# A change to a kernel

A Trainium2 kernel in raw Bass. Each change is traced through the code before it is run; then its result is given, and at the end why.

## The inputs

From the reference program:

~~~python
kernel_name = 'mk_flamingo_gated_d1_seqx_r2_3cc987'
~~~

The reference program's inputs, by name, type and shape:

~~~text
x: float32 [8, 512, 1024]
ctx_2048: float32 [8, 512, 1024]
g_xattn: float32 [1]
g_ffn: float32 [1]
L0_xattn_time_decay: float32 [1024]
L0_xattn_time_first: float32 [1024]
L0_ffn_w1: float32 [4096, 1024]
L0_ffn_b1: float32 [4096]
L0_ffn_w2: float32 [1024, 4096]
L0_ffn_b2: float32 [1024]
~~~

## The kernel

This version passes the check below. Parts that the changes do not touch are left out, as marked.

~~~python
import concourse.bass as bass
from concourse import mybir
from contextlib import ExitStack
F32 = mybir.dt.float32
BF16 = mybir.dt.bfloat16
ALU = mybir.AluOpType
ACT = mybir.ActivationFunctionType
AX = mybir.AxisListType.X
RMAX = bass.bass_isa.ReduceOp.max
class Chain:
    def __init__(self, eng, sem):
        self.eng, self.sem, self.base, self.n = eng, sem, 0, 0
    def __call__(self, ins):
        ins.then_inc(self.sem, 1)
        self.n += 1
        self.eng.wait_ge(self.sem, self.base + self.n)
    def enter(self, per_turn, turn):
        self.start = self.base + self.n
        self.base, self.n, self.per = self.start + per_turn * turn, 0, per_turn
    def leave(self, turns):
        assert self.n == self.per, (self.n, self.per)
        self.base, self.n = self.start + self.per * turns, 0
class Lagged(Chain):
    synced = 0
    def slot(self):
        if self.n - 1 > self.synced:
            self.eng.wait_ge(self.sem, self.base + self.n - 1)
        return self.n % 2
    def count(self, ins):
        ins.then_inc(self.sem, 1)
        self.n += 1
    def sync(self):
        self.eng.wait_ge(self.sem, self.base + self.n)
        self.synced = self.n
    def enter(self, per_turn, turn):
        super().enter(per_turn, turn)
        self.synced = 0
    def leave(self, turns):
        super().leave(turns)
        self.synced = 0
def ge(eng, sem, value):
    if not isinstance(value, int) or value > 0:
        eng.wait_ge(sem, value)
def flamingo_wkv_ffn(nc, x, ctx, g_xattn, g_ffn, time_decay, time_first, w1, b1, w2, b2, out):
    NB, T, D = x.shape
    I = w1.shape[0]
    P = 128
    NT = T // P
    NC = D // P
    NI = I // P
    HALF = D // 2
    CH = NC // 2
    NTB = NB
    G0 = 4
    NQ = NI // G0
    GT = 1024
    NG = NB * T // GT
    TB2 = 256
    NB2 = NB * T // TB2
    QMAX, QEPS, LNEPS = 127.0, 1e-8, 1e-5
    MAGIC = 12582912.0
    SHIFT, UCAP = 40.0, 87.0
    h_dram = nc.dram_tensor("h_spill", (NB2, P, NI, TB2), F32).ap()
    x2_dram = nc.dram_tensor("x2_spill", (NB, T, D), F32).ap()
    sw2_dram = nc.dram_tensor("sw2_row", (NC, P), F32).ap()
    def batch_view(t, b):
        return t[bass.ds(b, 1)].rearrange("o (t p) c -> p (o t) c", p=P)
    with ExitStack() as es:
        def sb(name, shape, dt):
            return es.enter_context(nc.sbuf_tensor(name, shape, dt))
        def sem(name):
            return es.enter_context(nc.semaphore(name))
        XS = NT * D
        A_W = 16384
        arena = sb("arena", [P, A_W + NB * XS], F32)
        def words(at, n):
            return arena[:, at:at + n]
        def x_at(b):
            return arena[:, bass.ds(A_W + b * XS, XS)].rearrange("p (t c) -> p t c", t=NT)
        V = [words(i * 2048, 2048).rearrange("p (t c) -> p t c", t=NT) for i in range(4)]
        EK = [words(8192 + i * 2048, 2048).rearrange("p (t c) -> p t c", t=NT) for i in range(2)]
        S_W = T + 2
        STATE = words(12288, 2 * S_W).rearrange("p (a s) -> p a s", a=2)
        ND = [words(13320 + i * 1024, 1024).rearrange("p (a s) -> p a s", a=2) for i in range(2)]
        Z = words(15368, T)
        def xqT(tb):
            return arena[:, bass.ds(tb * 2048, 2048)].bitcast(BF16).rearrange("p (c s) -> p c s", c=NC)
        HQ = [words(i * 4096, 4096).bitcast(BF16).rearrange("p (i s) -> p i s", i=NI) for i in range(2)]
        W1F0 = [words(i * D, D) for i in range(G0)]
        W1B0 = [words(8192 + i * 512, 512).bitcast(BF16) for i in range(G0)]
        X = [A_W + b * XS for b in range(NB)]
        ROWS = words(X[6] + 2048, P)
        W2T = words(X[0], 4 * XS).bitcast(BF16).rearrange("p (i h) -> p i h", i=NI)
        W1F = [words(X[4] + i * D, D) for i in range(2)]
        W1B = [words(X[4] + 2048 + i * 512, 512).bitcast(BF16) for i in range(2)]
        W1S = [words(a, 512).bitcast(BF16).rearrange("p (c i) -> p c i", c=NC)
               for a in (X[4] + 3072, X[4] + 3584, X[6], X[6] + 512)]
        W2F = words(X[5], I)
        HF = [words(X[4] + i * 2048, 2048) for i in range(4)]
        W2B = [words(X[6] + 1024 + i * 512, 512).bitcast(BF16) for i in range(2)]
        SROW = words(X[6] + 2048, D)
        BROW = words(X[6] + 3072, D)
        HST = [words(X[7] + i * GT, GT) for i in range(4)]
        X2B = [words(X[7] + i * D, D) for i in range(2)]
        T2B = [words(X[7] + (2 + i) * D, D) for i in range(2)]
        def h_ramp(tb):
            return arena[:, bass.ds(A_W - 2048 + tb * XS, 2048)].rearrange("p (i s) -> p i s", i=G0)
        w1T0 = sb("w1T0", [P, G0, NC, P], BF16)
        qb = sb("qb", [P, 2, D], BF16)
        identf = sb("identf", [P, P], F32)
        identb = sb("identb", [P, P], BF16)
        hmax = sb("hmax", [P, G0 * NTB + (NI - G0) * NG], F32)
        nm, ss, lv, rstd, rt, kb = (sb(n, [P, 2 * NT], F32) for n in
                                        ("nm", "ss", "lv", "rstd", "rt", "kb"))
        bns = sb("bns", [P, NT, 12], F32)
        bnm = sb("bnm", [P, NT, 2], F32)
        NTT = NB * NT
        nm2, ss2, mx2, rs2, tq2, qs, qo = (sb(n, [P, NTT], F32) for n in
                                           ("nm2", "ss2", "mx2", "rs2", "tq2", "qs", "qo"))
        cols = sb("cols", [P, 2 * NC + NI], F32)
        td, tf_, b1c = cols[:, 0:NC], cols[:, NC:2 * NC], cols[:, 2 * NC:2 * NC + NI]
        am1, sw1, iw1, sc1 = (sb(n, [P, 2 * G0], F32) for n in ("am1", "sw1", "iw1", "sc1"))
        am2, sw2 = (sb(n, [P, NC], F32) for n in ("am2", "sw2"))
        dec, eu, lsc, lbi = (sb(n, [P, NC], F32) for n in ("dec", "eu", "lsc", "lbi"))
        one = sb("one", [P, 24], F32)
        g2, tg = one[:, 0:2], one[:, 2:4]
        eps_c, magic_c = one[:, 4:5], one[:, 5:6]
        amr, ams, y0, y1, y2c, isx, sx = (one[:, i:i + 1] for i in range(6, 13))
        hmr, hms, sh, ish, tsh, iw2 = (one[:, i:i + 1] for i in range(13, 19))
        psum = es.enter_context(nc.psum_tensor("psum", [P, 8, 512], F32))
        def bank(k):
            return psum[:, k, :]
        def bank_t(k):
            return psum[:, k, :].bitcast(BF16).rearrange("p (c i) -> p c i", c=NC)
        SQ = psum[:, 6:8, :]
        SQ_LAST = (SQ, psum[:, 4:6, :])
        ident_f, ident_ok = sem("ident_f"), sem("ident_ok")
        const_ld, rows_zero, rows_T, w1a_ld = sem("const_ld"), sem("rows_zero"), sem("rows_T"), sem("w1a_ld")
        g_ld = sem("g_ld")
        x0_ld = [sem(f"x0_ld{t}") for t in range(NT)]
        x_ld = [sem(f"x_ld{i}") for i in range(2)]
        v_ld = [sem(f"v_ld{i}") for i in range(4)]
        tanh_ok, memset_ok, const_dve, const_ok = sem("tanh_ok"), sem("memset_ok"), sem("const_dve"), sem("const_ok")
        w1a_inv, w1a_b, w1a_t, w1_ready = sem("w1a_inv"), sem("w1a_b"), sem("w1a_t"), sem("w1_ready")
        bn_ready, x_r0, x_coef = sem("bn_ready"), sem("x_r0"), sem("x_coef")
        ek_ready, ekv_ready, ekv_dve = sem("ek_ready"), sem("ekv_ready"), sem("ekv_dve")
        bn2_ready = sem("bn2_ready")
        kv_T, scans, nd_ready, recip, y_ready, y_T, z_ready, x2_dve, x2_pool = (
            sem(n) for n in ("kv_T", "scans", "nd_ready", "recip", "y_ready", "y_T", "z_ready", "x2_dve", "x2_pool"))
        x2_sq, x2_max = sem("x2_sq"), sem("x2_max")
        x2_st, x2_st7 = sem("x2_st"), sem("x2_st7")
        v2_ready, r2_ready, am_ready, amr_ready, ylog_ready, q_coef = (
            sem(n) for n in ("v2_ready", "r2_ready", "am_ready", "amr_ready", "ylog_ready", "q_coef"))
        xn_ready, qb_ready, xq_T, xq_ready = (sem(n) for n in ("xn_ready", "qb_ready", "xq_T", "xq_ready"))
        mm1, gelu, h_max = sem("mm1"), sem("gelu"), sem("h_max")
        h_st = [sem(f"h_st{i}") for i in range(4)]
        w1_ld = [sem(f"w1_ld{i}") for i in range(2)]
        w1_inv, w1_b, w1_T = sem("w1_inv"), sem("w1_b"), sem("w1_T")
        w2_ld = sem("w2_ld")
        w2_inv, w2_b, w2_T, w2_ready = (sem(n) for n in ("w2_inv", "w2_b", "w2_T", "w2_ready"))
        sw2_st, srow_ld, brow_ld = sem("sw2_st"), sem("srow_ld"), sem("brow_ld")
        hm_ready, hmr_ready, h_coef, srow_ok, brow_ok = (
            sem(n) for n in ("hm_ready", "hmr_ready", "h_coef", "srow_ok", "brow_ok"))
        hf_ld = [sem(f"hf_ld{i}") for i in range(4)]
        hn_ready, hq_ready, mm2 = (sem(n) for n in ("hn_ready", "hq_ready", "mm2"))
        x2b_ld = [sem(f"x2b_ld{i}") for i in range(2)]
        x2b_ok, o_ready = sem("x2b_ok"), sem("o_ready")
        o_st = [sem(f"o_st{i}") for i in range(2)]
        dve_own, act_own = sem("dve_own"), sem("act_own")
        act_stat, pool_own = sem("act_stat"), sem("pool_own")
        act_steps, pool_steps, dve_steps = sem("act_steps"), sem("pool_steps"), sem("dve_steps")
        RAMP_GELU = G0 * NTB
        LAST = NB - 1
        EKV_DVE = (2, 3)
        SHARED = (1, 5, 6)
        def dve_chunks(b, c):
            return (NC - len(SHARED)) * b + c + 1 - sum(m <= c for m in SHARED)
        def pool_chunks(b, c):
            return len(SHARED) * b + sum(m <= c for m in SHARED)
        def wait_x2(eng, b, c):
            eng.wait_ge(x2_dve, dve_chunks(b, c))
            eng.wait_ge(x2_pool, pool_chunks(b, c))
        X_BN = {0: (0, 1), 1: (2,), 2: (3,)}
        X2_SUM, X2_SQUARE = {2: (0, 1), 3: (2,), 6: (3,)}, {3: 0, 4: 1, 5: 2, 6: 3}
        AHEAD = 2 * NT
        with nc.Block() as block:
            @block.sync
            def _(sp):
                def load_x(b, par):
                    sp.dma_start(x_at(b), batch_view(x, b)).then_inc(x_ld[par], 16)
                    load_v(b, par)
                def load_v(b, par):
                    for hf in range(2):
                        sp.dma_start(V[2 * par + hf], batch_view(ctx, b)[:, :, hf * HALF:(hf + 1) * HALF]
                                     ).then_inc(v_ld[2 * par + hf], 16)
                def load_x0(t):
                    sp.dma_start(x_at(0)[:, t, :], x[0, t * P:(t + 1) * P, :]).then_inc(x0_ld[t], 16)
                load_x0(0)
                for i, g in enumerate((g_xattn, g_ffn)):
                    sp.dma_start(g2[:, i:i + 1], g.rearrange("(a n) -> a n", a=1).to_broadcast([P, 1])
                                 ).then_inc(g_ld, 16)
                for t in range(1, NT):
                    load_x0(t)
                sp.wait_ge(rows_zero, 1)
                sp.dma_start(ROWS[0:NC, :], time_decay.rearrange("(c p) -> c p", p=P)).then_inc(const_ld, 16)
                sp.dma_start(ROWS[NC:2 * NC, :], time_first.rearrange("(c p) -> c p", p=P)).then_inc(const_ld, 16)
                sp.dma_start(ROWS[2 * NC:2 * NC + NI, :], b1.rearrange("(i p) -> i p", p=P)).then_inc(const_ld, 16)
                load_v(0, 0)
                load_x(1, 1)
                def store_x2(b, done):
                    wait_x2(sp, b, NC - 1)
                    sp.dma_start(batch_view(x2_dram, b), x_at(b)).then_inc(done, 16)
                def next_load(b, par):
                    sp.wait_ge(kv_T, NC * (b + 1))
                    load_x(b + 2, par)
                next_load(0, 0)
                with sp.Fori(0, 2) as it:
                    for k in range(2):
                        b = 2 * it + 1 + k
                        store_x2(b - 1, x2_st)
                        next_load(b, (1 + k) % 2)
                store_x2(4, x2_st)
                next_load(5, 1)
                store_x2(5, x2_st)
                sp.wait_ge(kv_T, NC * LAST)
                for i in range(G0):
                    sp.dma_start(W1F0[i], w1[i * P:(i + 1) * P, :]).then_inc(w1a_ld, 16)
                store_x2(6, x2_st)
                store_x2(7, x2_st7)
                def store_ramp(tb, k):
                    sp.wait_ge(gelu, G0 * (tb + 1))
                    for i in range(G0):
                        sp.dma_start(h_dram[bass.ds(2 * tb, 2), :, i, :].rearrange("t p s -> p t s"),
                                     h_ramp(tb)[:, i, :].rearrange("p (t s) -> p t s", t=2)
                                     ).then_inc(h_st[k], 16)
                for tb in range(NTB - 1):
                    store_ramp(tb, tb % 4)
                    if tb == 4:
                        for m in (4, 5):
                            sp.dma_start(W1F[m % 2], w1[m * P:(m + 1) * P, :]).then_inc(w1_ld[m % 2], 16)
                sp.wait_ge(w1_b, 1)
                sp.dma_start(W1F[0], w1[6 * P:7 * P, :]).then_inc(w1_ld[0], 16)
                sp.wait_ge(h_st[2], 2 * 16 * G0)
                sp.wait_ge(h_max, G0 * (NTB - 1))
                sp.dma_start(W2F, w2[0:P, :]).then_inc(w2_ld, 16)
                store_ramp(7, 3)
                def turn_dma(q, jj, last):
                    j = G0 * q + jj
                    if not last or jj == 0:
                        sp.wait_ge(w1_b, j - 2)
                        sp.dma_start(W1F[(jj + 3) % 2], w1[bass.ds((j + 3) * P, P), :]
                                     ).then_inc(w1_ld[(jj + 3) % 2], 16)
                    for tg in range(NG):
                        g = NG * (j - G0) + tg
                        sp.wait_ge(gelu, RAMP_GELU + g + 1)
                        sp.dma_start(h_dram[4 * tg:4 * tg + 4, :, bass.ds(j, 1), :].rearrange("t p o s -> p t (o s)"),
                                     HST[tg].rearrange("p (t s) -> p t s", t=4)).then_inc(h_st[tg], 16)
                        if tg == 2 and jj == (1 if last else 3):
                            sp.wait_ge(w2_b, 4 * q)
                            sp.dma_start(W2F, w2[bass.ds(q * P, P), :]).then_inc(w2_ld, 16)
                        if last and jj == G0 - 1 and tg == 1:
                            sp.wait_ge(w2_inv, NC)
                            sp.dma_start(sw2_dram.rearrange("c p -> p c"), sw2[:, :],
                                         allow_slow_non_contiguous=True).then_inc(sw2_st, 16)
                            for s in h_st:
                                sp.wait_ge(s, 2 * 16 * G0 + 16 * (NI - 8 - G0))
                            sp.wait_ge(w1_T, NI - G0)
                            sp.wait_ge(mm1, RAMP_GELU + NG * (NI - 2 - G0))
                            load_h_part(0, 0)
                            load_h_part(0, 1)
                        if last and jj == G0 - 1 and tg == 2:
                            sp.wait_ge(w2_b, 4 * NC)
                            load_h_part(0, 2)
                def load_h_part(B, k):
                    sp.dma_start(HF[k].rearrange("p (i s) -> p i s", i=8),
                                 h_dram[bass.ds(B, 1), :, 8 * k:8 * k + 8, :].rearrange("o p i s -> p (o i) s")
                                 ).then_inc(hf_ld[k], 16)
                with sp.Fori(1, NQ - 1) as q:
                    for jj in range(G0):
                        turn_dma(q, jj, False)
                sp.wait_ge(h_st[3], 2 * 16 * G0)
                sp.wait_ge(h_max, G0 * NTB)
                sp.dma_start(BROW, b2.rearrange("(a n) -> a n", a=1).to_broadcast([P, D])
                             ).then_inc(brow_ld, 16)
                for jj in range(G0):
                    turn_dma(NQ - 1, jj, True)
                for s in h_st:
                    sp.wait_ge(s, 2 * 16 * G0 + 16 * (NI - G0))
                load_h_part(0, 3)
                sp.wait_ge(sw2_st, 16)
                sp.dma_start(SROW, sw2_dram.rearrange("(a c) p -> a (c p)", a=1).to_broadcast([P, D])
                             ).then_inc(srow_ld, 16)
                sp.wait_ge(x2_st, 16 * 7)
                sp.wait_ge(x2_st7, 16)
                sp.wait_ge(h_max, RAMP_GELU + NG * (NI - G0))
                def load_h(B):
                    for k in range(4):
                        sp.wait_ge(hq_ready, 4 * (B - 1) + k + 1)
                        load_h_part(B, k)
                def x2_rows(t, B):
                    return t.rearrange("b s c -> (b s) c")[bass.ds(B * TB2, TB2), :]
                def load_x2(B, tt):
                    if not isinstance(B, int) or B > 0:
                        sp.wait_ge(o_st[tt], 16 * B)
                    sp.dma_start(X2B[tt], x2_rows(x2_dram, B)[tt * P:(tt + 1) * P, :]).then_inc(x2b_ld[tt], 16)
                def store_o(B, tt):
                    sp.wait_ge(o_ready, 2 * B + tt + 1)
                    sp.dma_start(x2_rows(out, B)[tt * P:(tt + 1) * P, :], X2B[tt]).then_inc(o_st[tt], 16)
                for tt in range(2):
                    load_x2(0, tt)
                load_h(1)
                with sp.Fori(1, NB2 - 1) as B:
                    load_h(B + 1)
                    for tt in range(2):
                        store_o(B - 1, tt)
                        load_x2(B, tt)
                for tt in range(2):
                    store_o(NB2 - 2, tt)
                    load_x2(NB2 - 1, tt)
                for tt in range(2):
                    store_o(NB2 - 1, tt)
                for tt in range(2):
                    sp.wait_ge(o_st[tt], 16 * NB2)
            @block.gpsimd
            def _(pool):
                nc.gpsimd.memset(ROWS, 0.0).then_inc(rows_zero, 1)
                nc.gpsimd.memset(identf[:, :], 0.0).then_inc(ident_f, 1)
                pool.wait_ge(ident_f, 1)
                nc.gpsimd.affine_select(out=identf[:, :], in_=identf[:, :], compare_op=ALU.not_equal, fill=1.0,
                                        base=0, pattern=[[-1, P]], channel_multiplier=1).then_inc(ident_f, 1)
# ... lines 331 to 333 left out
                def round_weights(dst, src, inv, done):
                    own(nc.gpsimd.tensor_scalar(src, src, inv, MAGIC, ALU.mult, ALU.add))
                    pool.sem_inc(pool_steps, 1)
                    nc.gpsimd.tensor_scalar(dst, src, 1.0, -MAGIC, ALU.mult, ALU.add).then_inc(done, 1)
                def link(ins):
                    own(ins)
                    pool.sem_inc(pool_steps, 1)
                def x_coefs(b, par):
                    c = slice(NT * par, NT * par + NT)
                    r_, v_, t_ = rstd[:, c], rt[:, c], lv[:, c]
                    pool.wait_ge(x_r0, b + 1)
                    pool.sem_inc(pool_steps, 1)
                    link(nc.gpsimd.tensor_scalar(v_, ss[:, c], 1.0 / D, LNEPS, ALU.mult, ALU.add))
                    link(nc.gpsimd.tensor_tensor(t_, r_, r_, ALU.mult))
                    link(nc.gpsimd.tensor_tensor(t_, t_, v_, ALU.mult))
                    link(nc.gpsimd.tensor_scalar(t_, t_, -0.5, 1.5, ALU.mult, ALU.add))
                    link(nc.gpsimd.tensor_tensor(r_, r_, t_, ALU.mult))
                    link(nc.gpsimd.tensor_tensor(kb[:, c], nm[:, c], r_, ALU.mult))
                    nc.gpsimd.tensor_scalar(kb[:, c], kb[:, c], 1.0, -SHIFT, ALU.mult, ALU.add).then_inc(x_coef, 1)
                POOL_LINKS = 6
                def ekv(b, gen, par, hf, tiles):
                    pool.wait_ge(v_ld[2 * par + hf], 16 * gen)
                    for t in tiles:
                        pool.wait_ge(ek_ready, NC * b + NT * hf + t + 1)
                        v = V[2 * par + hf][:, t, :]
                        nc.gpsimd.tensor_tensor(v, v, EK[hf][:, t, :], ALU.mult).then_inc(ekv_ready, 1)
                def divide(n, s):
                    pool.wait_ge(recip, n + 1)
                    nd = ND[s % 2]
                    nc.gpsimd.tensor_tensor(nd[:, 0, :], nd[:, 0, :], nd[:, 1, :], ALU.mult).then_inc(y_ready, 1)
                def residual(b, c):
                    pool.wait_ge(z_ready, pool_chunks(b, c))
                    pool.sem_inc(pool_steps, 1)
                    xs = x_at(b)[:, :, c * P:(c + 1) * P]
                    nc.gpsimd.tensor_tensor(xs, xs, Z.rearrange("p (t c) -> p t c", t=NT), ALU.add
                                            ).then_inc(x2_pool, 1)
                def batch(b, gen, gen_next, par, last):
                    for s in range(NC):
                        if s >= 2 and s - 2 in SHARED:
                            residual(b, s - 2)
                        elif s + NC - 2 in SHARED and not (isinstance(b, int) and b == 0):
                            residual(b - 1, s + NC - 2)
                        if s < 2:
# ... lines 377 to 381 left out
                        divide(NC * b + s, s)
                        if s == 3 and not last:
                            x_coefs(b + 1, 1 - par)
                        if last and s >= CH:
                            i = s - CH
                            pool.wait_ge(w1a_inv, i + 1)
                            pool.wait_ge(kv_T, NC * LAST + CH)
                            round_weights(W1B0[i], W1F0[i], iw1[:, i:i + 1], w1a_b)
                x_coefs(0, 0)
                ekv(0, 1, 0, 0, (0, 1))
                batch(0, 1, 1, 0, False)
                with pool.Fori(0, (NB - 2) // 2) as it:
                    own.enter(2 * POOL_LINKS, it)
                    batch(2 * it + 1, it + 1, it + 2, 1, False)
                    batch(2 * it + 2, it + 2, it + 2, 0, False)
                own.leave((NB - 2) // 2)
                batch(LAST, NB // 2, None, 1, True)
                for c in (NC - 2, NC - 1):
                    if c in SHARED:
                        residual(LAST, c)
                pool.wait_ge(am_ready, 1)
                nc.gpsimd.partition_all_reduce(ams, amr, P, RMAX).then_inc(amr_ready, 1)
                def round_w1(m, slot, k):
                    pool.wait_ge(w1_inv, m + 1)
                    ge(pool, w1_T, m - 1)
                    pool.sem_inc(pool_steps, 1)
                    round_weights(W1B[slot], W1F[slot], iw1[:, G0 + k:G0 + k + 1], w1_b)
                def round_w2(u, r, slot, k):
                    pool.wait_ge(w2_inv, r + 1)
                    ge(pool, w2_T, u - 1)
                    pool.sem_inc(pool_steps, 1)
                    round_weights(W2B[slot], W2F[:, k * D:(k + 1) * D], iw2, w2_b)
                pool.wait_ge(h_st[1], 2 * 16 * G0)
                pool.wait_ge(h_max, 6 * G0)
                round_w1(0, 0, 0)
                round_w1(1, 1, 1)
                def turn_pool(q, jj, last):
                    if not last or jj < 2:
                        round_w1(G0 * (q - 1) + jj + 2, jj % 2, (jj + 2) % G0)
                    if last:
                        for u in (2 * jj, 2 * jj + 1):
                            round_w2(G0 * (q - 1) + u, q - 1 + u // 4, u % 2, u % 4)
                    else:
                        round_w2(G0 * (q - 1) + jj, q - 1, jj % 2, jj)
                for jj in range(G0):
                    turn_pool(1, jj, False)
                with pool.Fori(2, NQ - 1) as q:
                    own.enter(2 * G0, q - 2)
                    for jj in range(G0):
                        turn_pool(q, jj, False)
                own.leave(NQ - 3)
                for jj in range(G0):
                    turn_pool(NQ - 1, jj, True)
                pool.wait_ge(hm_ready, 1)
                nc.gpsimd.partition_all_reduce(hms, hmr, P, RMAX).then_inc(hmr_ready, 1)
                def add_bias(B, tt):
                    pool.wait_ge(x2b_ld[tt], 16 * (B + 1))
                    nc.gpsimd.tensor_tensor(X2B[tt], X2B[tt], BROW, ALU.add).then_inc(x2b_ok, 1)
                pool.wait_ge(brow_ok, 1)
                with pool.Fori(0, NB2) as B:
                    for tt in range(2):
                        add_bias(B, tt)
            @block.scalar
            def _(act):
                own = Chain(act, act_own)
                stat = Lagged(act, act_stat)
                def apart():
                    act.sem_inc(act_steps, 1)
                def x_rsqrt(b, par):
                    c = slice(NT * par, NT * par + NT)
                    act.wait_ge(bn_ready, b + 1)
                    own(nc.scalar.activation(lv[:, c], ss[:, c], ACT.Ln, scale=1.0 / D, bias=eps_c))
                    nc.scalar.activation(rstd[:, c], lv[:, c], ACT.Exp, scale=-0.5).then_inc(x_r0, 1)
                def exp_k(b, par, hf, tiles):
                    act.wait_ge(x_coef, b + 1)
                    ge(act, kv_T, NC * (b - 1) + CH * (hf + 1))
                    apart()
                    for t in tiles:
                        c = NT * par + t
                        nc.scalar.activation(EK[hf][:, t, :], x_at(b)[:, t, hf * HALF:(hf + 1) * HALF], ACT.Exp,
                                             scale=rstd[:, c:c + 1], bias=kb[:, c:c + 1]).then_inc(ek_ready, 1)
                def x2_sums(b, tiles):
                    wait_x2(act, b, NC - 1)
                    for t in tiles:
                        k = stat.slot()
                        apart()
                        stat.count(nc.scalar.activation(qb[:, k, :], x_at(b)[:, t, :], ACT.Identity, scale=-1.0 / D,
                                                        accum_out=nm2[:, bass.ds(NT * b + t, 1)]))
                def x2_square(b, t):
                    stat.sync()
                    if t:
                        act.wait_ge(x2_max, NT * b + t)
                    apart()
                    nc.scalar.activation(SQ, x_at(b)[:, t, :].rearrange("p (a s) -> p a s", a=2), ACT.Square,
                                         bias=nm2[:, bass.ds(NT * b + t, 1)],
                                         accum_out=ss2[:, bass.ds(NT * b + t, 1)]).then_inc(x2_sq, 1)
                def scale_y(b, c):
                    act.wait_ge(y_T, NC * b + c + 1)
                    ge(act, x2_pool, pool_chunks(b, c) - 1)
                    nc.scalar.activation(Z, bank(4 + c % 2), ACT.Identity, scale=tg[:, 0:1]).then_inc(z_ready, 1)
                def reciprocal(n, s):
                    den = ND[s % 2][:, 1, :]
                    act.wait_ge(nd_ready, n + 1)
                    own(nc.scalar.activation(den, den, ACT.Ln, scale=lsc[:, s:s + 1]))
                    nc.scalar.activation(den, den, ACT.Exp, scale=-1.0, bias=lbi[:, s:s + 1]).then_inc(recip, 1)
                def batch(b, par, first, last):
                    for s in range(NC):
                        if s >= 2 and s - 2 in SHARED:
                            scale_y(b, s - 2)
                        elif s + NC - 2 in SHARED and not first:
                            scale_y(b - 1, s + NC - 2)
                        reciprocal(NC * b + s, s)
                        if s == 0:
                            exp_k(b, par, 1, (2, 3))
                        if not last:
                            if s == 3:
                                x_rsqrt(b + 1, 1 - par)
                            if s in (4, 5):
                                exp_k(b + 1, 1 - par, 0, (2 * s - 8, 2 * s - 7))
                            if s == 7:
                                exp_k(b + 1, 1 - par, 1, (0, 1))
                        if s in X2_SUM and not first:
                            x2_sums(b - 1, X2_SUM[s])
                        if s in X2_SQUARE and not first:
                            x2_square(b - 1, X2_SQUARE[s])
                act.wait_ge(g_ld, 32)
                nc.scalar.activation(tg, g2, ACT.Tanh).then_inc(tanh_ok, 1)
                nc.scalar.preload_act_table_set("natural_log_exp_and_others")
                act.wait_ge(memset_ok, 1)
                x_rsqrt(0, 0)
                act.wait_ge(const_dve, 1)
                own(nc.scalar.activation(dec[:, :], td[:, :], ACT.Exp))
                nc.scalar.activation(dec[:, :], dec[:, :], ACT.Exp, scale=-1.0).then_inc(const_ok, 1)
                nc.scalar.activation(eu[:, :], tf_[:, :], ACT.Exp).then_inc(const_ok, 1)
                own(nc.scalar.activation(lsc[:, :], lbi[:, :], ACT.Exp))
                exp_k(0, 0, 0, range(NT))
                exp_k(0, 0, 1, (0, 1))
                batch(0, 0, True, False)
                with act.Fori(0, (NB - 2) // 2) as it:
                    own.enter(2 * (NC + 1), it)
                    stat.enter(2 * NT, it)
                    batch(2 * it + 1, 1, False, False)
                    batch(2 * it + 2, 0, False, False)
                own.leave((NB - 2) // 2)
                stat.leave((NB - 2) // 2)
                batch(LAST, 1, False, True)
                for c in (NC - 2, NC - 1):
                    if c in SHARED:
                        scale_y(LAST, c)
                x2_sums(LAST, (0,))
                stat.sync()
                for t in range(NT):
                    c = NT * LAST + t
                    if t == 1:
                        act.wait_ge(bn2_ready, 1)
                    if t >= 2:
                        act.wait_ge(x2_max, c - 1)
                    nc.scalar.activation(SQ_LAST[t % 2], x_at(LAST)[:, t, :].rearrange("p (a s) -> p a s", a=2),
                                         ACT.Square, bias=nm2[:, c:c + 1], accum_out=ss2[:, c:c + 1]
                                         ).then_inc(x2_sq, 1)
                act.wait_ge(v2_ready, 1)
                own(nc.scalar.activation(rs2[:, :], tq2[:, :], ACT.Ln))
                nc.scalar.activation(rs2[:, :], rs2[:, :], ACT.Exp, scale=-0.5).then_inc(r2_ready, 1)
                act.wait_ge(amr_ready, 2)
                own(nc.scalar.activation(y0, ams, ACT.Ln))
                nc.scalar.activation(y0, y0, ACT.Exp, scale=-0.5).then_inc(ylog_ready, 1)
                def normalise(k):
                    xt = arena[:, bass.ds(A_W + k * D, D)]
                    nc.scalar.activation(xt, xt, ACT.Identity, scale=qs[:, bass.ds(k, 1)], bias=qo[:, bass.ds(k, 1)]
                                         ).then_inc(xn_ready, 1)
                def ramp_gelu(tb, i):
                    act.wait_ge(mm1, G0 * tb + i + 1)
                    apart()
                    nc.scalar.activation(h_ramp(tb)[:, i, :], bank(i), ACT.Gelu, scale=sc1[:, i:i + 1],
                                         bias=b1c[:, i:i + 1]).then_inc(gelu, 1)
                act.wait_ge(x2_st, 16 * 7)
                act.wait_ge(x2_st7, 16)
                act.wait_ge(q_coef, 1)
                for k in range(AHEAD):
                    normalise(k)
                act.wait_ge(q_coef, 2)
                with act.Fori(0, NTB - 2) as tb:
                    for i in range(G0):
                        ramp_gelu(tb, i)
                        normalise(NT * tb + i + AHEAD)
                for tb in (NTB - 2, NTB - 1):
                    for i in range(G0):
                        ramp_gelu(tb, i)
                        if NT * tb + i + AHEAD < NTT:
                            normalise(NT * tb + i + AHEAD)
                def group_gelu(q, jj, tg):
                    j = G0 * q + jj
                    g = NG * (j - G0) + tg
                    act.wait_ge(mm1, RAMP_GELU + g + 1)
                    act.wait_ge(h_st[tg], 2 * 16 * G0 + 16 * (j - G0))
                    act.wait_ge(h_max, RAMP_GELU + g - 3)
                    apart()
                    nc.scalar.activation(HST[tg].rearrange("p (a s) -> p a s", a=2),
                                         psum[:, 2 * (tg % 2):2 * (tg % 2) + 2, :], ACT.Gelu,
                                         scale=sc1[:, G0 + jj:G0 + jj + 1], bias=b1c[:, bass.ds(j, 1)]).then_inc(gelu, 1)
                with act.Fori(1, NQ) as q:
                    for jj in range(G0):
                        for g in range(NG):
                            group_gelu(q, jj, g)
                def scale_h(B, quarters):
                    for k in quarters:
                        act.wait_ge(hf_ld[k], 16 * (B + 1))
                        nc.scalar.activation(HF[k], HF[k], ACT.Identity, scale=ish, bias=magic_c).then_inc(hn_ready, 1)
                act.wait_ge(h_coef, 1)
                scale_h(0, range(1, 4))
                with act.Fori(1, NB2) as B:
                    scale_h(B, range(4))
            @block.vector
            def _(dve):
                own = Chain(dve, dve_own)
                def scan(n, s):
                    kv = psum[:, 2 * (s % 2):2 * (s % 2) + 2, :]
                    dve.wait_ge(kv_T, n + 1)
                    ge(dve, nd_ready, n)
                    nc.vector.tensor_copy(STATE[:, :, 0:1], kv[:, :, 0:1]).then_inc(scans, 1)
                    for a in range(2):
                        nc.vector.tensor_tensor_scan(out=STATE[:, a, 1:T + 1], data0=dec[:, s:s + 1].to_broadcast([P, T]),
                                                     data1=kv[:, a, :], initial=0.0, op0=ALU.mult, op1=ALU.add
                                                     ).then_inc(scans, 1)
                    dve.wait_ge(scans, 3 * n + 3)
                    ge(dve, y_T, n - 1)
                    nc.vector.scalar_tensor_tensor(out=ND[s % 2], in0=kv, scalar=eu[:, s:s + 1],
                                                   in1=STATE[:, :, 0:T], op0=ALU.mult, op1=ALU.add
                                                   ).then_inc(nd_ready, 1)
                def residual(b, n, s):
                    dve.wait_ge(y_T, n + 1)
                    xs = x_at(b)[:, :, s * P:(s + 1) * P]
                    nc.vector.scalar_tensor_tensor(out=xs, in0=bank(4 + s % 2).rearrange("p (t c) -> p t c", t=NT),
                                                   scalar=tg[:, 0:1], in1=xs, op0=ALU.mult, op1=ALU.add
                                                   ).then_inc(x2_dve, 1)
                def newton(r, v, t):
                    own(nc.vector.tensor_tensor(t, r, r, ALU.mult))
                    own(nc.vector.tensor_tensor(t, t, v, ALU.mult))
                    own(nc.vector.tensor_scalar(t, t, -0.5, 1.5, ALU.mult, ALU.add))
                    own(nc.vector.tensor_tensor(r, r, t, ALU.mult))
                def bn_half(b, t, a):
                    return nc.vector.bn_stats(bns[:, t, 6 * a:6 * a + 6], x_at(b)[:, t, a * HALF:(a + 1) * HALF])
                def bn_join(tiles):
                    dve.sem_inc(dve_steps, 1)
                    for t in tiles:
                        last_bn = nc.vector.bn_aggr(bnm[:, t, :], bns[:, t, :])
                    own(last_bn)
                def x_bn(b, gen, par, t):
                    if gen is None:
                        dve.wait_ge(x0_ld[t], 16)
                    else:
                        dve.wait_ge(x_ld[par], 16 * gen)
                    bn_half(b, t, 0)
                    return bn_half(b, t, 1)
                def x_moments(last_bn, par):
                    own(last_bn)
                    bn_join(range(NT))
                    c = slice(NT * par, NT * par + NT)
                    own(nc.vector.tensor_scalar(nm[:, c], bnm[:, :, 0], -1.0, None, ALU.mult))
                    nc.vector.tensor_scalar(ss[:, c], bnm[:, :, 1], float(D), None, ALU.mult
                                            ).then_inc(bn_ready, 1)
                X_LINKS = 3
                X2_BN = range(1, NT)
                def x2_bn(a):
                    wait_x2(dve, LAST, CH * (a + 1) - 1)
                    for t in X2_BN:
                        last_bn = bn_half(LAST, t, a)
                    if a:
                        own(last_bn)
                        bn_join(X2_BN)
                        nc.vector.tensor_scalar(nm2[:, NT * LAST + 1:NTT], bnm[:, 1:NT, 0], -1.0, None, ALU.mult
                                                ).then_inc(bn2_ready, 1)
                def w_scales(am, sw, inv):
                    own(nc.vector.tensor_scalar(sw, am, 1.0 / QMAX, QEPS, ALU.mult, ALU.max))
                    dve.sem_inc(dve_steps, 1)
                    return nc.vector.reciprocal(inv, sw)
                def prep_w1a(i):
                    dve.wait_ge(w1a_ld, 16 * G0)
                    own(nc.vector.tensor_reduce(am1[:, i:i + 1], W1F0[i], axis=AX, op=ALU.max,
                                                apply_absolute_value=True))
                    w_scales(am1[:, i:i + 1], sw1[:, i:i + 1], iw1[:, i:i + 1]).then_inc(w1a_inv, 1)
                def evict_w1a(i):
                    dve.wait_ge(w1a_t, i + 1)
                    nc.vector.tensor_copy(w1T0[:, i], bank_t(i)).then_inc(w1_ready, 1)
                def x2_largest(b, t):
                    dve.wait_ge(x2_sq, NT * b + t + 1)
                    nc.vector.tensor_reduce(mx2[:, bass.ds(NT * b + t, 1)], SQ, axis=mybir.AxisListType.XY, op=ALU.max
                                            ).then_inc(x2_max, 1)
                def batch(b, gen_next, par, first, last):
                    for s in range(NC):
                        n = NC * b + s
                        scan(n, s)
                        if s >= 2 and s - 2 not in SHARED:
                            residual(b, n - 2, s - 2)
                        elif s < 2 and s + NC - 2 not in SHARED and not first:
                            residual(b - 1, n - 2, s + NC - 2)
                        if s in X_BN and not last:
                            for t in X_BN[s]:
                                last_bn = x_bn(b + 1, gen_next, 1 - par, t)
                            if t == NT - 1:
                                x_moments(last_bn, 1 - par)
                        if last and 1 <= s <= G0:
                            prep_w1a(s - 1)
                        if s >= 4 and not first:
                            x2_largest(b - 1, s - 4)
                        if last and s == CH + 2:
                            x2_bn(0)
                own(nc.vector.memset(eps_c, LNEPS))
                own(nc.vector.memset(STATE[:, :, :], 0.0))
                nc.vector.memset(magic_c, MAGIC).then_inc(memset_ok, 1)
                for t in range(NT):
                    last_bn = x_bn(0, None, 0, t)
# ... lines 694 to 713 left out
                N = NC * NB
                for c in (NC - 2, NC - 1):
                    if c not in SHARED:
                        residual(LAST, N - NC + c, c)
                x2_bn(1)
                for t in range(NT):
                    dve.wait_ge(x2_sq, NT * LAST + t + 1)
                    nc.vector.tensor_reduce(mx2[:, NT * LAST + t:NT * LAST + t + 1], SQ_LAST[t % 2],
                                            axis=mybir.AxisListType.XY, op=ALU.max).then_inc(x2_max, 1)
                nc.vector.tensor_scalar(tq2[:, :], ss2[:, :], 1.0 / D, LNEPS, ALU.mult, ALU.add).then_inc(v2_ready, 1)
                dve.wait_ge(v2_ready, 1)
                dve.wait_ge(x2_max, NTT)
                own(nc.vector.reciprocal(qo[:, :], tq2[:, :]))
                own(nc.vector.tensor_tensor(qo[:, :], qo[:, :], mx2[:, :], ALU.mult))
# ... lines 728 to 742 left out
                def round_x(k, t):
                    dve.wait_ge(xn_ready, k + 1)
                    ge(dve, xq_T, k - 1)
                    tb_x = arena[:, bass.ds(A_W + k * D, D)]
                    nc.vector.tensor_scalar(qb[:, t % 2, :], tb_x, MAGIC, -MAGIC, ALU.add, ALU.add).then_inc(qb_ready, 1)
                def evict_x(tb, t):
                    dve.wait_ge(xq_T, NT * tb + t + 1)
                    nc.vector.tensor_copy(xqT(tb)[:, :, t * P:(t + 1) * P], bank_t(4 + t)).then_inc(xq_ready, 1)
                def ramp_max(tb, i):
                    c = G0 * tb + i
                    dve.wait_ge(gelu, c + 1)
                    nc.vector.tensor_reduce(hmax[:, bass.ds(c, 1)], h_ramp(tb)[:, i, :], axis=AX, op=ALU.max,
                                            apply_absolute_value=True).then_inc(h_max, 1)
                def prep_w1(m, slot, k, gen):
                    col = G0 + k
                    dve.wait_ge(w1_ld[slot], 16 * gen)
                    own(nc.vector.tensor_reduce(am1[:, col:col + 1], W1F[slot], axis=AX, op=ALU.max,
                                                apply_absolute_value=True))
                    own(w_scales(am1[:, col:col + 1], sw1[:, col:col + 1], iw1[:, col:col + 1]))
                    nc.vector.tensor_scalar(sc1[:, col:col + 1], sw1[:, col:col + 1], sx, None, ALU.mult).then_inc(w1_inv, 1)
# ... lines 763 to 798 left out
                def evict_w1(m, slot):
                    dve.wait_ge(w1_T, m + 1)
                    nc.vector.tensor_copy(W1S[slot], bank_t(6 + slot % 2)).then_inc(w1_ready, 1)
                def prep_w2(r):
                    dve.wait_ge(w2_ld, 16 * (r + 1))
                    c = bass.ds(r, 1)
                    own(nc.vector.tensor_reduce(am2[:, c], W2F, axis=AX, op=ALU.max, apply_absolute_value=True))
                    w_scales_last = w_scales(am2[:, c], sw2[:, c], iw2)
                    w_scales_last.then_inc(w2_inv, 1)
                W2_LINKS = 2
                def evict_w2(u, r, k):
                    dve.wait_ge(w2_T, u + 1)
                    nc.vector.tensor_copy(W2T[:, 8 * k:8 * k + 8, bass.ds(r * P, P)], bank_t(4 + k % 2)).then_inc(w2_ready, 1)
# ... lines 812 to 817 left out
                def group_max(q, jj, tg_):
                    g = NG * (G0 * (q - 1) + jj) + tg_
                    dve.wait_ge(gelu, RAMP_GELU + g + 1)
                    nc.vector.tensor_reduce(hmax[:, bass.ds(RAMP_GELU + g, 1)], HST[tg_], axis=AX, op=ALU.max,
                                            apply_absolute_value=True).then_inc(h_max, 1)
# ... lines 823 to 858 left out
                def round_h(B, k, par):
                    dve.wait_ge(hn_ready, 4 * B + k)
                    if not isinstance(B, int) or B >= 2:
                        dve.wait_ge(mm2, 2 * (B - 1))
                    nc.vector.tensor_scalar(HQ[par][:, 8 * k:8 * k + 8, :],
                                            HF[k].rearrange("p (i s) -> p i s", i=8), -MAGIC, None, ALU.add
                                            ).then_inc(hq_ready, 1)
                def finish(B, tt):
                    dve.wait_ge(mm2, 2 * B + tt + 1)
                    own(nc.vector.tensor_tensor(T2B[tt].rearrange("p (a s) -> p a s", a=2),
                                                psum[:, 2 * tt:2 * tt + 2, :],
                                                SROW.rearrange("p (a s) -> p a s", a=2), ALU.mult))
                    dve.wait_ge(x2b_ok, 2 * B + tt + 1)
                    nc.vector.tensor_tensor(X2B[tt], X2B[tt], T2B[tt], ALU.add).then_inc(o_ready, 1)
# ... lines 873 to 885 left out
                with dve.Fori(0, (NB2 - 2) // 2) as it:
                    own.enter(4, it)
                    for par in range(2):
                        B = 2 * it + 2 + par
# ... lines 890 to 897 left out
            def _(pe):
                def transposes(dst, src, n, ident):
                    for i in range(n):
                        last = nc.tensor.transpose(dst(i), src(i), ident)
                    return last
# ... lines 903 to 905 left out
                def kv_transpose(b, par, c):
                    n, hf, cc = NC * b + c, c // CH, c % CH
                    if cc == 0:
                        pe.wait_ge(ekv_ready, NC * b + NT * (hf + 1) - len(EKV_DVE))
                    ge(pe, nd_ready, n - 1)
                    for a, src in enumerate((V[2 * par + hf], EK[hf])):
                        last = transposes(lambda t: bank(2 * (c % 2) + a)[:, t * P:(t + 1) * P],
                                          lambda t: src[:, t, cc * P:(cc + 1) * P], NT, identf[:, :])
                    last.then_inc(kv_T, 1)
                def y_transpose(b, s):
                    pe.wait_ge(y_ready, NC * b + s + 1)
                    bb, c = (b, s - 2) if s >= 2 else (b - 1, s + NC - 2)
                    if not isinstance(bb, int) or bb >= 0:
                        if c in SHARED:
                            pe.wait_ge(z_ready, pool_chunks(bb, c))
                        else:
                            pe.wait_ge(x2_dve, dve_chunks(bb, c))
                    transposes(lambda t: bank(4 + s % 2)[:, t * P:(t + 1) * P],
                               lambda t: ND[s % 2][:, 0, t * P:(t + 1) * P], NT, identf[:, :]).then_inc(y_T, 1)
                def batch(b, par, first, last):
                    for s in range(NC):
                        if s < NC - 1:
                            kv_transpose(b, par, s + 1)
                        elif not last:
                            kv_transpose(b + 1, 1 - par, 0)
                        if s:
                            y_transpose(b, s - 1)
                        elif not first:
                            y_transpose(b - 1, NC - 1)
# ... lines 935 to 947 left out
                def xq_transpose(k, t):
                    pe.wait_ge(qb_ready, k + 1)
                    ge(pe, xq_ready, k - 3)
                    transposes(lambda c: bank_t(4 + t)[:, c, :], lambda c: qb[:, t % 2, c * P:(c + 1) * P], NC,
                               identb[:, :]).then_inc(xq_T, 1)
                def w1_transpose(m, slot):
                    pe.wait_ge(w1_b, m + 1)
                    pe.wait_ge(w1_ready, G0 + m - 1)
                    transposes(lambda c: bank_t(6 + slot)[:, c, :], lambda c: W1B[slot][:, c * P:(c + 1) * P], NC,
                               identb[:, :]).then_inc(w1_T, 1)
                def ramp_product(tb, i):
                    ge(pe, gelu, G0 * (tb - 1) + i + 1)
                    for c in range(NC):
                        last = nc.tensor.matmul(bank(i), w1T0[:, i, c, :], xqT(tb)[:, c, :],
                                                start=(c == 0), stop=(c == NC - 1))
                    last.then_inc(mm1, 1)
                def ramp(tb, more):
                    pe.wait_ge(xq_ready, NT * (tb + 1))
                    for i in range(G0):
                        ramp_product(tb, i)
                        if more:
                            for t in ((0, 1), (2,), (3,), ())[i]:
                                xq_transpose(NT * (tb + 1) + t, t)
                        elif i in (1, 2):
                            w1_transpose(i - 1, i - 1)
                pe.wait_ge(x2_max, NTT)
                for t in range(NT):
                    xq_transpose(t, t)
# ... lines 976 to 980 left out
                def w2_transpose(u, slot):
                    pe.wait_ge(w2_b, u + 1)
                    ge(pe, w2_ready, u - 1)
                    transposes(lambda c: bank_t(4 + slot)[:, c, :], lambda c: W2B[slot][:, c * P:(c + 1) * P], NC,
                               identb[:, :]).then_inc(w2_T, 1)
                def group_product(q, jj, tg_):
                    j = G0 * q + jj
                    g = NG * (j - G0) + tg_
                    if tg_ == 0:
                        pe.wait_ge(w1_ready, j + 1)
                    pe.wait_ge(gelu, RAMP_GELU + g - 1)
                    for c in range(NC):
                        for h in range(2):
                            last = nc.tensor.matmul(bank(2 * (tg_ % 2) + h), W1S[jj][:, c, :],
                                                    xqT(2 * tg_ + h)[:, c, :], start=(c == 0), stop=(c == NC - 1))
                    last.then_inc(mm1, 1)
                def turn_pe(q, jj, last):
                    for k in range(NG):
                        group_product(q, jj, k)
                    if not last or jj < 2:
                        w1_transpose(G0 * (q - 1) + jj + 2, jj % 2)
                    if last:
                        for u in (2 * jj, 2 * jj + 1):
                            w2_transpose(G0 * (q - 1) + u, u % 2)
                    else:
                        w2_transpose(G0 * (q - 1) + jj, jj % 2)
# ... lines 1007 to 1013 left out
                def block_product(B, par):
                    for tt in range(2):
                        ge(pe, o_ready, 2 * (B - 1) + tt + 1)
                        for i in range(NI):
                            if tt == 0 and i % 8 == 0:
                                pe.wait_ge(hq_ready, 4 * B + i // 8 + 1)
                            for h in range(2):
                                last = nc.tensor.matmul(bank(2 * tt + h), HQ[par][:, i, tt * P:(tt + 1) * P],
                                                        W2T[:, i, h * 512:(h + 1) * 512],
                                                        start=(i == 0), stop=(i == NI - 1))
                        last.then_inc(mm2, 1)
# ... lines 1025 to 1030 left out
_INS = ['x', 'ctx_2048', 'g_xattn', 'g_ffn', 'L0_xattn_time_decay', 'L0_xattn_time_first',
        'L0_ffn_w1', 'L0_ffn_b1', 'L0_ffn_w2', 'L0_ffn_b2']
def kernel(**inputs):
# ... lines 1034 to 1039 left out
    for name in _INS:
        a = _np.ascontiguousarray(inputs[name])
        arrays[f"in_{name}_dram"] = a
        args.append(nc.dram_tensor(f"in_{name}_dram", a.shape, _mybir.dt.from_np(a.dtype), kind="ExternalInput").ap())
    shape = inputs['x'].shape
    args.append(nc.dram_tensor("out_0_dram", shape, _mybir.dt.float32, kind="ExternalOutput").ap())
# ... lines 1046 to 1049 left out
~~~

## The check

Each version is built for the chip and then run in the instruction-level simulator with its race detector on. The run must end, and the outputs must be finite and agree with the reference within bounds. A version can fail by a data race, a semaphore race, a deadlock, NaN or inf, wrong values, a read of memory that it has not written, or a refusal by the build. The simulator fills memory that was never written with NaN and refuses most reads of bytes that still belong to an earlier tile. The race detector takes semaphore waits and drains, with what follows from them, as order. Queue order serves between TensorE's matmuls and transposes, except in the row-tile case below; on another engine it does not order a compute instruction's write after an earlier compute instruction's read, whatever the distance. It also counts as data races, when nothing orders them, two engines on one PSUM bank and 32-partition quadrant, reads included; two matmuls from different row tiles of one tiling mode into one bank and quadrant; and two Pool instructions in which different Q7 cores both read or both write the same 16 partitions, the cores being counted from each operand's start partition. A wait on an engine's compute instruction covers its earlier compute instructions. Most reads of SBUF or PSUM bytes last written under another tensor's name are refused, padding included.

## Change 1, to the kernel above

~~~diff
--- before.py
+++ after.py
@@ -172,7 +172,7 @@
         RAMP_GELU = G0 * NTB
         LAST = NB - 1
         EKV_DVE = (2, 3)
-        SHARED = (1, 5, 6)
+        SHARED = (0, 1, 3, 5, 6, 7)
         def dve_chunks(b, c):
             return (NC - len(SHARED)) * b + c + 1 - sum(m <= c for m in SHARED)
         def pool_chunks(b, c):
~~~

### Trace

1. The diff has one hunk: `SHARED = (1, 5, 6)` becomes `(0, 1, 3, 5, 6, 7)`. It moves chunks 0, 3 and 7 from the DVE `residual` to ACT `scale_y` plus Pool `residual`. Touched: `Z`, chunks of `x_at(b)`, banks 4 and 5, and `x2_dve`, `x2_pool`, `z_ready`.

2. Counts, with NC=8. `dve_chunks(b,c)` is 2b + c+1 - (shared m<=c): c=2 gives 2b+1, c=4 and c=7 give 2b+2. `pool_chunks` for c=0,1,3,5,6,7 gives 6b+1 to 6b+6. DVE increments `x2_dve` only at s=4 and s=6. Both conditions at s<2 now exclude it, since 6 and 7 are shared. Pool and ACT take c=0,1,3,5 at s=2,3,5,7, then c=6,7 of the previous batch at s=0,1. Batch 7 ends in the loop over `(NC - 2, NC - 1)`: Pool reaches 48 and DVE 16. The order matches the formulas, and each semaphore has one incrementing engine.

3. Is the single `Z` overwritten early, now that more shared chunks are adjacent? `scale_y` waits `ge(act, x2_pool, pool_chunks(b, c) - 1)`. For b=0,c=0 this is 0 and is skipped, and no earlier user exists. For b=1,c=0 it is 6, the finish of residual(0,7). For b=7,c=7 it is 47. Each wait names the previous reader of `Z`, and Pool reads only after `z_ready` at 1, 7 and 48 respectively.

4. Do banks 4 and 5 collide? `y_transpose(b,s)` reuses bank 4+s%2 after chunk s-2 of the same parity. Bank 4 in batch b: c=0 is read by ACT; PE waits `z_ready` 6b+1 before c=2. DVE reads c=2; PE waits `x2_dve` 2b+1 before c=4, then 2b+2 before c=6. ACT reads c=6, and PE waits 6b+5 before the next c=0. Bank 5 goes c=1,3,5,7, all read by ACT, with `z_ready` waits 6b+2, 3, 4, 6. Every change of accessor follows a wait.

5. Could a cycle form? At batch b:
 - ACT s=1 needs y_T 8b. PE issues that transpose at s=0, after kv_transpose(b,1), using the divide from the previous batch.
 - ACT s=2 needs y_T 8b+1 (PE s=1, from recip at ACT s=0) and `x2_pool` 6b (Pool s=1, fed by ACT s=1).
 - Pool s=2 needs `z_ready` 6b+1, issued before ACT's reciprocal(2).
 - PE s=3 waits that same value for c=2, after issuing kv_transpose(b,4), so DVE scan 4 can start.
 - ACT s=5 needs y_T 8b+4 (PE s=4) and `x2_pool` 6b+2 (Pool s=3). Pool s=3 then meets `x_coefs`, fed by ACT s=3 and DVE s=2.
 - ACT s=7 needs `x2_pool` 6b+3 from Pool s=5.
 All dependencies point backwards. Parts of Pool's `batch` for s<2 and some outer calls are left out, so nothing is claimed of them.

6. Does the last batch stall on DVE? `x2_bn(0)` at s=6 waits `x2_dve` 15 and `x2_pool` 45. DVE has issued c=2 and c=4, reaching 16. The 45th is Pool residual c=3 at s=5, needing ACT s=5 and y_T 60, neither of which needs DVE past s=6. At Pool s=4 `w1a_inv` 1 comes from DVE s=1. `x2_bn(1)` waits 16 and 48; c=6 and c=7 come from the tail loops.

7. Is a new Pool write of x racing a reader? Chunk 0 was read by DVE `bn_half` and ACT `exp_k` half 0. Pool waits `z_ready`, which covers ACT's earlier exps and follows y_T, y_ready, recip and nd_ready, the last after DVE's statistics. Chunk 7 is read by `exp_k` half 1 at ACT s=0, before its own `scale_y`. Later readers (`x2_sums`, `store_x2`) wait both counts.

8. What did the removed DVE waits order? `residual` waited y_T n-1 after `scan(n)` had waited the same value. Only the tail's y_T 64 was extra, and `x2_bn(1)` gains it through `x2_pool` 48. ACT writing `SQ_LAST[1]` over banks 4 and 5 follows its own `x2_pool` 48 wait, which covers its read of bank 5.

9. Are the operands legal and `tg` visible? Pool touches only SBUF; ACT reads PSUM, and the Trainium skill's PSUM page bars GpSimd alone from it. `tg` is written by the Tanh before `x_rsqrt`, whose `own` wait covers it before the earlier first use at c=0. The values stay x + tg*y in fp32.

10. The riskiest new access is ACT's rewrite of `Z` one step after Pool's previous use. It is closed by `ge(act, x2_pool, pool_chunks(b, c) - 1)`. No printed line leaves an access unordered or a count short, so a pass is forecast, with slight doubt from the omitted lines.

Verdict before the run: it passes the check (chance of passing: 92 in 100).

### Result

The version failed with a data race.

~~~text
PsumBankConflict: PSUM bank conflict (core 0): Activation WRITE(psum) and the earlier DVE READ(psum) both use PSUM bank 6, partitions 0-31, and nothing orders them: the earlier instruction is DVE instruction #436 and engine Activation is only synchronized with DVE instructions through #435.
Prior Instruction I-3329 : DVE TensorReduce wait:S[x2_sq]>=28 out=[dt.float32@mx2_set+27:[[32, 128], [1, 1]]] in=[dt.float32@psum_set+3072:[[4096, 128], [512, 2], [1, 512]]] op=AluOpType.max axis=AxisListType.XY  update:S[x2_max]++1
Current Instruction I-2172 : ACT Activation wait:S[act_stat]>=29 out=[dt.float32@psum_set+3072:[[4096, 128], [1, 1024]], dt.float32@ss2_set+28:[[32, 128], [1, 1]]] in=[dt.float32@arena_set+45056:[[49152, 128], [1, 1024]], dt.float32@nm2_set+28:[[32, 128], [1, 1]], 1, 0] func=ActivationFunctionType.Square  update:S[x2_sq]++1
~~~

## Trying a fix

DVE's `x2_largest(6, 3)` waits `x2_sq` 28, reads `SQ` into `mx2` column 27 and raises `x2_max` to 28; it runs at s=7 of batch 7. ACT's tail square for t=0, column 28, overwrites `SQ` without an `x2_max` wait. It relied on `wait_x2` in `x2_sums(LAST, (0,))`: with the old `SHARED`, DVE's last `x2_dve` increment was chunk 7's, in the tail after that reduction. The new `SHARED` line makes chunk 4 the last, at s=6, so ACT knows DVE only through `nd_ready` 64, one instruction short. ACT must wait for `x2_max` 28 before t=0. `x2_square` with t=0 has the same gap, but the next batch's `reciprocal` waits on `nd_ready` cover it; bn2_ready covers t=1.

~~~diff
--- before.py
+++ after.py
@@ -530,4 +530,5 @@
                         scale_y(LAST, c)
                 x2_sums(LAST, (0,))
+                act.wait_ge(x2_max, NT * LAST)
                 stat.sync()
                 for t in range(NT):
~~~

The wait for `x2_max` 28 names the reduction in the message, so the write of banks 6 and 7 follows it. It cannot deadlock: that reduction needs only `x2_sq` 28, from ACT's square at s=6 of batch 7, and scan 63. The 29th increment needs `x2_sq` 29, issued after the new wait, so no semaphore race arises. The remaining risk is another order lost with the DVE residuals in omitted lines; the printed ones show none. Chance of passing: 90 in 100.

The patched version passed the check.

The run confirms the missing order and shows no further fault in the check; the patched version was not run on a chip. The patch cures the fault: the wait names exactly the last reader of `SQ` before that square. Scan 63 in the forecast stands for more than it names: `x2_bn(0)` stands earlier in DVE's queue, with waits for `x2_dve` 15 and `x2_pool` 45, which step 6 shows are met.

## Why change 1 failed

The rule that decides the case is the check's: a wait on an engine's compute instruction covers its earlier compute instructions, and none that come later. The passing kernel protected the first tail square by that rule alone: `wait_x2(act, LAST, 7)` needed `x2_dve` 40, an increment queued behind the read of `SQ`.

A chip is exposed too: nothing forces the order. The Trainium skill's PSUM page says two engines overlapping on one bank and quadrant raise `PSUM_COLLISION`, with wrong or dropped data, and an early write would spoil the maximum.

The trace in hindsight. Step 8 was too narrow; what it says of the removed waits holds. It asked what the "removed DVE waits" ordered and answered "Only the tail's y_T 64 was extra". It looked at waits inside the removed `residual`, not at what its `then_inc(x2_dve, 1)` carried to engines that wait on it. Step 6 had the decisive fact, that DVE reaches 16 with c=4 at s=6, but used it only for deadlock. Step 7 treated the waits on both counts as ordering x alone.

In step 8 `SQ_LAST[1]` was checked on banks 4 and 5, while `SQ_LAST[0]` on banks 6 and 7 was never visited. Setting `x2_largest(b - 1, s - 4)` at s=7 beside the unguarded t=0 trip would have shown the gap, which the patched version closes with one wait. Step 10's claim that no printed line leaves an access unordered is therefore false. Step 9's "GpSimd alone" is false too, though nothing here turns on it: DMA cannot reach PSUM either, and TensorE cannot read it. The counts in step 2 recount correctly.

To carry over. When a change moves an increment that some wait counts to an earlier instruction, list every engine that waits on it and check which earlier instructions of the incrementing engine, on any buffer or PSUM bank, that wait used to cover. Here the lost cover was a read of `SQ`, unrelated to the data the semaphore names.
